# A change to a kernel

A Trainium2 kernel in Tile for eight cores. Each change is traced through the code before it is run; then its result is given, and at the end why.

## The inputs

From the reference program:

~~~python
kernel_name = 'mk_adaln_d1_jaxref_r8_41a9a2'
_drawn_inputs = setup_float32
def setup_float32(seed: int=0):
    np.random.seed(seed)
    _w = jnp.asarray
    def _L0_attn_setup():
        import jax, jax.numpy as jnp
        import numpy as np
        NUM_HEADS = 16
        key = jax.random.key(0)
        k1, k2, k3 = jax.random.split(key, 3)
        B, S, H = (2, 256, 256)
        x = jax.random.normal(k1, (B, S, H), dtype=jnp.float32)
        lim_qkv = (6.0 / (H + 3 * H)) ** 0.5
        lim_out = (6.0 / (H + H)) ** 0.5
        Wqkv = jax.random.uniform(k2, (3 * H, H), jnp.float32, -lim_qkv, lim_qkv)
        bqkv = jnp.zeros((3 * H,), jnp.float32)
        Wout = jax.random.uniform(k3, (H, H), jnp.float32, -lim_out, lim_out)
        bout = jnp.zeros((H,), jnp.float32)
        return {'x': x, 'Wqkv': Wqkv, 'bqkv': bqkv, 'Wout': Wout, 'bout': bout}
    _L0_attn_in = _L0_attn_setup()
    def _L0_ffn_setup():
        import jax, jax.numpy as jnp
        import numpy as np
        E, H, I = (8, 256, 512)
        TOP_K = 1
        B, S = (1, 256)
        key = jax.random.key(0)
        ks = jax.random.split(key, 7)
        std = 0.02
        return {'hidden_states': jax.random.normal(ks[0], (B, S, H), dtype=jnp.float32), 'router_w': jax.random.normal(ks[1], (E, H), dtype=jnp.float32) * std, 'gate_up_proj': jax.random.normal(ks[2], (E, H, 2 * I), dtype=jnp.float32) * std, 'down_proj': jax.random.normal(ks[3], (E, I, H), dtype=jnp.float32) * std, 'shared_gate_w': jax.random.normal(ks[4], (H, I), dtype=jnp.float32) * std, 'shared_up_w': jax.random.normal(ks[5], (H, I), dtype=jnp.float32) * std, 'shared_down_w': jax.random.normal(ks[6], (I, H), dtype=jnp.float32) * std}
    _L0_ffn_in = _L0_ffn_setup()
    _L0_c = _w((lambda *s: np.random.randn(*s).astype(np.float32) * 0.05)(4, 256))
    _L0_wmod = _w((lambda *s: np.random.randn(*s).astype(np.float32) * 0.05)(256, 6 * 256) * 256 ** (-0.5))
    _d = {'L0_attn_x': _L0_attn_in['x'], 'L0_attn_Wqkv': _L0_attn_in['Wqkv'], 'L0_attn_bqkv': _L0_attn_in['bqkv'], 'L0_attn_Wout': _L0_attn_in['Wout'], 'L0_attn_bout': _L0_attn_in['bout'], 'L0_ffn_router_w': _L0_ffn_in['router_w'], 'L0_ffn_gate_up_proj': _L0_ffn_in['gate_up_proj'], 'L0_ffn_down_proj': _L0_ffn_in['down_proj'], 'L0_ffn_shared_gate_w': _L0_ffn_in['shared_gate_w'], 'L0_ffn_shared_up_w': _L0_ffn_in['shared_up_w'], 'L0_ffn_shared_down_w': _L0_ffn_in['shared_down_w'], 'L0_c': _L0_c, 'L0_wmod': _L0_wmod}
    _x0 = _d['L0_attn_x']
    _d['L0_attn_x'] = jax.random.normal(jax.random.fold_in(jax.random.key(0), 1), (4, 512, 256), dtype=_x0.dtype)
    del _x0
    return _d
def setup_float32(seed=0):
    import zlib
    import numpy as np
    out = dict(_drawn_inputs(seed))
    spreads = {'L0_attn_bqkv': (0.0, 0.309), 'L0_attn_bout': (0.0, 0.332)}
    factors = {'L0_ffn_router_w': 8.0,
     'L0_ffn_gate_up_proj': 8.0,
     'L0_ffn_down_proj': 8.0,
     'L0_ffn_shared_gate_w': 8.0,
     'L0_ffn_shared_up_w': 8.0,
     'L0_ffn_shared_down_w': 8.0}
    for name, (base, spread) in spreads.items():
        noise = np.random.default_rng([zlib.crc32(name.encode()), seed]).standard_normal(out[name].shape)
        drawn = base * np.exp(spread * noise) if base else spread * noise
        out[name] = jnp.asarray(drawn.astype(out[name].dtype))
    for name, factor in factors.items():
        out[name] = (out[name] * factor).astype(out[name].dtype)
    return out
def setup_inputs():
    return {k: jnp.asarray(v).astype(jnp.bfloat16) for k, v in setup_float32(0).items()}
~~~

## The kernel

This version passes the check below. Parts that the changes do not touch are left out, as marked.

~~~python
from concourse import bass, mybir
import concourse.tile as tile
from concourse.libnrt import PhysicalAddress, get_dma_mask_from_physical, logical_to_physical_core_id
F32 = mybir.dt.float32
I32 = mybir.dt.int32
BF = mybir.dt.bfloat16
H16 = mybir.dt.float16
ACT = mybir.ActivationFunctionType
ALU = mybir.AluOpType
AX = mybir.AxisListType
ET = mybir.EngineType
SAFE_HI = 1.1420073898156842e26
SAFE_LO = 8.756510762696521e-27
def input_shard_spec():
    b = ("core_a", "core_b")
    return {
        "L0_attn_x": (b, None, None),
        "L0_c": (b, None),
    }
def kernel(tc, ins, outs):
    nc = tc.nc
    x_d = ins["L0_attn_x"]
# ... lines 23 to 35 left out
    V, A, P, G, S = nc.vector, nc.scalar, nc.tensor, nc.gpsimd, nc.sync
    import contextlib
    with contextlib.ExitStack() as st:
        cp = st.enter_context(tc.tile_pool(name="const", bufs=1))
        wp = st.enter_context(tc.tile_pool(name="work", bufs=2))
        ps = st.enter_context(tc.psum_pool(name="ps", bufs=1))
        def big(shape, dt, name):
            return ps.tile(shape, dt, tag="big", bufs=2, name=name)
        def ob(shape, dt, name):
            return ps.tile(shape, dt, tag="ob", bufs=2, name=name)
        def sm(shape, dt, name):
            return ps.tile(shape, dt, tag="sm", bufs=2, name=name)
        def T(shape, dt, name):
            return cp.tile(shape, dt, name=name)
# ... lines 50 to 55 left out
        A.dma_start(out=xt[:, 0:2], in_=xr[:, 0:2])
# ... lines 57 to 108 left out
        ones_h = T([128, 128], H16, "ones_h")
# ... lines 110 to 117 left out
        G.affine_select(out=idf[:], in_=idf[:], pattern=[[-1, 128]], compare_op=ALU.not_equal, fill=1.0, base=0, channel_multiplier=1)
        G.affine_select(out=mask2[:], in_=mask2[:], pattern=[[1, 2], [2, 64]], compare_op=ALU.is_ge, fill=0.0, base=0, channel_multiplier=-1)
        G.affine_select(out=Mc[:], in_=Mc[:], pattern=[[-16, 8]], compare_op=ALU.is_ge, fill=0.0, base=0, channel_multiplier=1)
        G.affine_select(out=Mc[:], in_=Mc[:], pattern=[[16, 8]], compare_op=ALU.is_ge, fill=0.0, base=15, channel_multiplier=-1)
        PN = [T([128, 16, 128], BF, "PN0"), T([128, 16, 128], BF, "PN1")]
        Va = T([128, 4, 16, 17], H16, "Va")
        iota_s = T([128, 8, 64], H16, "iota_s")
        iota_p = T([128, 4], F32, "iota_p")
        e256 = T([128, 8], H16, "e256")
        def pool_consts():
            G.memset(Va[:, :, :, 16:17], 1.0)
            G.memset(PN[0][:, :, 0:64], 0.0)
            G.iota(iota_s[:], pattern=[[256, 8], [1, 64]], base=0, channel_multiplier=0, allow_small_or_imprecise_dtypes=True)
            for hf in range(2):
                G.iota(iota_p[hf * 64:(hf + 1) * 64, :], pattern=[[512, 4]], base=256 * hf, channel_multiplier=1, allow_small_or_imprecise_dtypes=True)
            G.iota(e256[:], pattern=[[2, 8]], base=0, channel_multiplier=0, allow_small_or_imprecise_dtypes=True)
            G.affine_select(out=tri[:], in_=tri[:], pattern=[[1, 128]], compare_op=ALU.is_gt, fill=0.0, base=0, channel_multiplier=-1)
            G.memset(PN[1][:, :, 0:64], 0.0)
# ... lines 136 to 139 left out
        def keep_warm(p, n):
            for _ in range(n):
                P.matmul(p[:, 0:512], lhsT=warm[:, 0:128], rhs=warm[:], start=True, stop=True)
# ... lines 143 to 159 left out
        def bn(t):
            V.bn_stats(st1[:, t, :], xt[:, t, :])
        def ag(t):
            V.bn_aggr(mv1[:, t, :], st1[:, t, :])
        def rstd1(hf):
            r = rs1[:, 2 * hf:2 * hf + 2]
            A.activation(r, mv1[:, 2 * hf:2 * hf + 2, 1], ACT.Ln, bias=eps[:])
        def rstd1b(hf):
            r = rs1[:, 2 * hf:2 * hf + 2]
            A.activation(r, r, ACT.Exp, scale=-0.5)
        def ln_z(hf):
            for t in (2 * hf, 2 * hf + 1):
                V.tensor_scalar(z1[:, t, :], xt[:, t, :], mv1[:, t, 0:1], rs1[:, t:t + 1], ALU.subtract, ALU.mult)
        def ln_T(hf):
            pp = []
            for k in range(2):
                p = ob([128, 256], H16, "hTp")
                for i in range(2):
                    P.transpose(p[:, i * 128:(i + 1) * 128], z1[:, 2 * hf + i, k * 128:(k + 1) * 128], idh[:])
                pp.append(p)
            return pp
        def ln_evac(hf, pp):
            sl = slice(256 * hf, 256 * hf + 256)
            V.tensor_scalar(hT[:, 0, sl], pp[0][:], mA[:, 2:3], mA[:, 0:1], ALU.mult, ALU.add)
            if hf:
                V.tensor_scalar(hT[:, 1, sl], pp[1][:], mA[:, 3:4], mA[:, 1:2], ALU.mult, ALU.add)
            else:
                A.activation(hT[:, 1, sl], pp[1][:], ACT.Identity, scale=mA[:, 3:4], bias=mA[:, 1:2])
        def modcols(base, name):
            p = sm([128, 4], F32, name + "_p")
            for i in range(4):
                for k in range(2):
                    P.matmul(p[:, i:i + 1], lhsT=wm[:, k, base + 128 * i: base + 128 * (i + 1)], rhs=schl[:, 0, k:k + 1], start=(k == 0), stop=(k == 1 and i < 2))
                if i >= 2:
                    P.matmul(p[:, i:i + 1], lhsT=ones_b[:], rhs=orow[:, 0:1], start=False, stop=True)
            m = T([128, 4], F32, name)
            A.copy(m[:], p[:])
            return m
        def wtrans(src, j0, name):
            p = sm([128, 2, 256], BF, name)
            for k in range(2):
                for j in range(2):
                    P.transpose(p[:, k, j * 128:(j + 1) * 128], src[:, j0 + j, k * 128:(k + 1) * 128], idb[:])
            return p
        bq16 = T([128, 256], H16, "bq16")
        wqkT = T([128, 2, 2, 256], H16, "wqkT")
        wvT = T([128, 2, 256], H16, "wvT")
        bn(0)
        bn(1)
        V.tensor_scalar(ce[:], ce[:], 1.0, None, ALU.add)
        ag(0)
        ag(1)
        V.reciprocal(cr[:], ce[:])
        rstd1(0)
        rstd1b(0)
        A.copy(Mh[:], Mc[:].unsqueeze(2).to_broadcast([128, 8, 128]))
        V.tensor_tensor(scf[:], pc[:], cr[:], ALU.mult)
        rwT = T([128, 2, 8], F32, "rwT")
        V.tensor_copy(schl[:, 0, :], scf[:])
        ln_z(0)
        V.tensor_tensor(schl[:, 1, :], scf[:], schl[:, 0, :], ALU.subtract)
        mA = modcols(0, "mA")
        ppa = ln_T(0)
# ... lines 223 to 226 left out
        V.tensor_scalar(wqkT[:, 0], pq[:], 0.25, None, ALU.mult)
        A.copy(wqkT[:, 1], pk[:])
        prw = ob([128, 2, 8], BF, "prw")
        for k in range(2):
            P.transpose(prw[:, k, :], rw[:, k * 128:(k + 1) * 128], idb[0:8, 0:8])
# ... lines 232 to 238 left out
        V.tensor_copy(mask[:], mask2[:, bass.ds(par_v, 1), :].rearrange("p a m -> p (a m)"))
        Qc = [T([128, 2, 128], H16, "Qc0"), T([128, 2, 128], H16, "Qc1")]
        Qm = [T([128, 2, 8, 128], H16, "Qm0"), T([128, 2, 8, 128], H16, "Qm1")]
        KT = [T([128, 2, 256], H16, "KT0"), T([128, 2, 256], H16, "KT1")]
        def q_mm(hf):
            p = sm([128, 2, 128], F32, "qp")
            for g in range(2):
                for k in range(2):
                    own = hT[:, k, 256 * hf:256 * hf + 256].rearrange("p (i two) -> p two i", two=2)[:, bass.ds(par_p, 1)].rearrange("p a i -> p (a i)")
                    P.matmul(p[:, g, :], lhsT=wqkT[:, 0, k, 128 * g:128 * g + 128], rhs=own, start=(k == 0), stop=False)
                P.matmul(p[:, g, :], lhsT=bq16[:, 128 * g:128 * g + 128], rhs=ones_b[:], start=False, stop=True)
            return p
        def k_mm(hf):
            p = sm([128, 2, 256], F32, "kp")
            for g in range(2):
                for k in range(2):
                    P.matmul(p[:, g, :], lhsT=wqkT[:, 1, k, 128 * g:128 * g + 128], rhs=hT[:, k, 256 * hf:256 * hf + 256], start=(k == 0), stop=(k == 1))
            return p
        def v_mm(hf):
            p = sm([128, 2, 256], F32, "vp")
            for i in range(2):
                kb = 2 * hf + i
                for k in range(2):
                    P.matmul(p[:, i, :], lhsT=hT[:, k, kb * 128:(kb + 1) * 128], rhs=wvT[:, k, :], start=(k == 0), stop=(k == 1))
            return p
        def v_evac(hf, p):
            V.tensor_tensor(Va[:, 2 * hf:2 * hf + 2, :, 0:16], p[:].rearrange("p i (h d) -> p i h d", d=16),
                            bv[:].rearrange("p (h d) -> p h d", d=16).unsqueeze(1).to_broadcast([128, 2, 16, 16]), ALU.add)
        def q_expand(hf, g):
            V.tensor_tensor(Qm[hf][:, g], Mh[:], Qc[hf][:, g].unsqueeze(1).to_broadcast([128, 8, 128]), ALU.mult)
        PTs = {}
        def sc_mm(t, kb, g):
            p = big([128, 2, 512], F32, "s")
            kt = KT[kb // 2]
            for i in range(2):
                gg = i if g is None else g
                r = Qm[t][:, gg, :, 64:128] if g is None else Qm[t][:, gg, 4 * i:4 * i + 4, :]
                P.matmul(p[:, i, :], lhsT=kt[:, gg, (kb % 2) * 128:(kb % 2) * 128 + 128], rhs=r, start=True, stop=True)
            return p
        def exp_(t, kb, g, p):
            if g is None:
                A.activation(PN[t][:, :, 64:128], p[:].rearrange("p g (h m) -> p (g h) m", m=64), ACT.Exp)
                return
            pt = PTs[t, kb, g] = T([128, 8, 128], BF, f"PT{t}{kb}{g}")
            A.activation(pt[:], p[:].rearrange("p i (h m) -> p (i h) m", m=128), ACT.Exp)
        def mask_(t, kb, g):
            if g is None:
                v = PN[t][:, :, 64:128]
                (G if t else V).tensor_tensor(v, v, mask[:].unsqueeze(1).to_broadcast([128, 16, 64]), ALU.mult)
            elif kb == 2 * t:
                v = PTs[t, kb, g][:, :, 0:64]
                V.tensor_tensor(v, v, mask[:].unsqueeze(1).to_broadcast([128, 8, 64]), ALU.mult)
# ... lines 291 to 293 left out
        def pv_mm(t, kb, g):
            hs = range(16) if g is None else range(8 * g, 8 * g + 8)
            us = U1 if t else U0
            for h in hs:
                l = PN[t][:, h, :] if g is None else PTs[t, kb, g][:, h % 8, :]
                P.matmul(O[t][:, 17 * h:17 * h + 17], lhsT=l, rhs=Va[:, kb, h, :], start=((t, kb, g) == us[0] and h == hs[0]), stop=((t, kb, g) == us[-1] and h == hs[-1]))
        sps = {}
# ... lines 301 to 303 left out
        gcol = T([128, 4], F32, "gcol")
        dgb = T([128, 2, 128], H16, "dgb")
        dmb = T([128, 4, 128], H16, "dmb")
        dbo = T([128, 2, 128], H16, "dbo")
        gb = T([128, 256], F32, "gb")
        wos = T([128, 2, 256], H16, "wos")
        woT = T([128, 2, 256], H16, "woT")
        sdg = T([128, 4, 256], BF, "sdg")
        srow = T([128, 512], H16, "srow")
        wr = T([128, 2, 25], F32, "wr")
        w2 = T([128, 2, 8], F32, "w2")
# ... lines 315 to 320 left out
        lgb = T([128, 2, 8], F32, "lgb")
        sbr, cbr = srow[:, 0:256], srow[:, 256:512]
        def split3(dst, src, name):
            r = T([128, 2, 8], F32, name + "r")
            V.tensor_copy(dst[:, 0], src)
            yield
            V.tensor_tensor(r[:], src, dst[:, 0], ALU.subtract)
            yield
            V.tensor_copy(dst[:, 1], r[:])
            yield
            V.tensor_tensor(dst[:, 2], r[:], dst[:, 1], ALU.subtract)
        def m_wr():
            for k in range(2):
                G.tensor_scalar(wr[:, k, 0:8], rwT[:, k], mB[:, 2 + k:3 + k], None, ALU.mult)
                G.tensor_scalar(wr[:, k, 8:16], rwT[:, k], mB[:, k:k + 1], None, ALU.mult)
        def m_wr2():
            for k in range(2):
                G.tensor_scalar(wr[:, k, 16:24], wr[:, k, 0:8], gv[:, 4 + k:5 + k], None, ALU.mult)
            G.tensor_copy(wr[:, :, 24], gv[:, 4:6])
        def m_xoT():
            p = ob([128, 2, 256], BF, "pxr")
            for k in range(2):
                for t in range(2):
                    P.transpose(p[:, k, 128 * t:128 * t + 128], xo[:, t, k * 128:(k + 1) * 128], idb[:])
            return p
        def m_w2():
            p = sm([128, 25], F32, "pcl")
            for k in range(2):
                P.matmul(p[:], lhsT=ones_f[:], rhs=wr[:, k], start=(k == 0), stop=(k == 1))
            return p
        def m_w2b(p):
            for k in range(2):
                V.scalar_tensor_tensor(w2[:, k], p[:, 0:8], -1.0 / 256.0, wr[:, k, 0:8], ALU.mult, ALU.add)
            V.tensor_scalar(b8[:], p[:, 0:8], p[:, 24:25], -1.0 / 256.0, ALU.mult, ALU.mult)
            V.tensor_copy(c8[:], p[:, 8:16])
            V.tensor_tensor(b8[:], b8[:], p[:, 16:24], ALU.add)
        def m_M():
            p = sm([128, 2, 8], F32, "pM")
            for k in range(2):
                n = 0
                for j in range(2):
                    for i in range(3):
                        P.matmul(p[:, k], lhsT=wos[:, j, 128 * k:128 * k + 128], rhs=w23[:, i, j], start=(n == 0), stop=(n == 5))
                        n += 1
            return p
        def m_gates():
            p = big([128, 10], F32, "pgm")
            for i in range(4):
                for k in range(2):
                    P.matmul(p[:, i:i + 1], lhsT=wm[:, k, 768 + 128 * i:896 + 128 * i], rhs=schl[:, 0, k:k + 1], start=(k == 0), stop=(k == 1 and i < 2))
                if i >= 2:
                    P.matmul(p[:, i:i + 1], lhsT=ones_b[:], rhs=orow[:, 0:1], start=False, stop=True)
            for j in range(4):
                base = (512, 640, 1280, 1408)[j]
# ... lines 375 to 379 left out
            for j in range(2):
                P.matmul(p[:, 8 + j:9 + j], lhsT=bor[:, 128 * j:128 * j + 128], rhs=ones_b[:, 0:1], start=True, stop=True)
            return p
        def m_gates2(p):
            A.copy(mg[:], p[:])
        def m_gates3():
            m_wr()
            G.tensor_scalar(gs[:], gv[:, 0:4], 0.0, 2.0, ALU.is_ge, ALU.mult)
            G.tensor_scalar(gs[:], gs[:], -1.0, None, ALU.add)
            G.tensor_tensor(gcol[:], gv[:, 0:4], gs[:], ALU.mult)
            G.tensor_scalar(gcol[:], gcol[:], 0.25, None, ALU.max)
            G.tensor_tensor(gcol[:], gcol[:], gs[:], ALU.mult)
            G.tensor_tensor(gv[:, 4:6], gv[:, 4:6], gcol[:, 0:2], ALU.mult)
            m_wr2()
            for j in range(2):
                G.tensor_scalar(wos[:, j], wo[:, j], gcol[:, j:j + 1], None, ALU.mult)
            for j in range(2):
                G.tensor_scalar(dbo[:, j], idh[:], gv[:, 4 + j:5 + j], None, ALU.mult)
            for j in range(4):
                G.tensor_scalar(dmb[:, j], idh[:], mB[:, j:j + 1], None, ALU.mult)
        def m_dgb():
            for j in range(2):
                G.tensor_scalar(dgb[:, j], idh[:], gcol[:, 2 + j:3 + j], None, ALU.mult)
        def m_gb():
            p = sm([128, 256], F32, "pgb")
            for j in range(2):
                P.matmul(p[:, 128 * j:128 * j + 128], lhsT=ones_h[:], rhs=dgb[:, j], start=True, stop=True)
            return p
        def m_gb2(p):
            A.copy(gb[:], p[:])
        def m_sdg():
            G.tensor_tensor(sdg[:], sdn[:], gb[:].unsqueeze(1).to_broadcast([128, 4, 256]), ALU.mult)
        def m_rows():
            p = big([128, 512], F32, "prow")
            for j in range(4):
                P.matmul(p[:, 128 * j:128 * j + 128], lhsT=ones_h[:], rhs=dmb[:, j], start=True, stop=True)
            return p
        def m_wo():
            p = sm([128, 2, 256], H16, "pw")
            for k in range(2):
                for j in range(2):
                    P.transpose(p[:, k, j * 128:(j + 1) * 128], wos[:, j, k * 128:(k + 1) * 128], idh[:])
            V.tensor_copy(woT[:], p[:])
        x1 = T([128, 2, 256], F32, "x1")
        h2 = T([128, 2, 256], BF, "h2")
        h2T = T([128, 2, 256], BF, "h2T")
        oh = T([128, 2, 8], BF, "oh")
        lgm = T([128, 2], F32, "lgm")
        rcp = T([128, 2, 16], F32, "rcp")
        at = T([128, 2, 16, 16], H16, "at")
        atT = T([128, 2, 2, 128], H16, "atT")
        z2 = T([128, 2, 256], H16, "z2")
        h2a = T([128, 2, 256], H16, "h2a")
        mv = T([128, 2, 2], F32, "mv")
        s2 = T([128, 2, 6], F32, "s2")
        rs = T([128, 2], F32, "rs")
        pst = {}
        def p_norm(t):
            o = O[t][:, 0:272].rearrange("p (h d) -> p h d", d=17)
            V.reciprocal(rcp[:, t], o[:, :, 16])
            V.tensor_tensor(at[:, t], o[:, :, 0:16], rcp[:, t].unsqueeze(2).to_broadcast([128, 16, 16]), ALU.mult)
        def p_tr(t, pool):
            pt = pool([128, 2, 128], H16, "atTp")
            for k in range(2):
                P.transpose(pt[:, k, :], at[:, t].rearrange("p h d -> p (h d)")[:, k * 128:(k + 1) * 128], idh[:])
            pst["atp", t] = pt
            if t == 0 or pool is big:
                V.tensor_copy(atT[:, t], pt[:])
        def p_res(t, px, first=True):
            pst["px", t] = px
            P.matmul(px, lhsT=idb[:], rhs=xo[:, t, :], start=first, stop=False)
            for j in range(2):
                P.matmul(px[:, 128 * j:128 * j + 128], lhsT=ones_h[:], rhs=dbo[:, j], start=False, stop=False)
        def p_out(t):
            px = pst["px", t]
            for k in range(2):
                P.matmul(px, lhsT=atT[:, t, k, :], rhs=woT[:, k, :], start=False, stop=(k == 1))
        def p_st(t):
            V.bn_stats(s2[:, t], pst["px", t])
            V.bn_aggr(mv[:, t], s2[:, t])
        def p_rs(t):
            A.activation(rs[:, t:t + 1], mv[:, t, 1:2], ACT.Ln, bias=eps[:])
            A.activation(rs[:, t:t + 1], rs[:, t:t + 1], ACT.Exp, scale=-0.5)
        def p_z2(t):
            px = pst["px", t]
            V.tensor_scalar(z2[:, t], px, mv[:, t, 0:1], rs[:, t:t + 1], ALU.subtract, ALU.mult)
        nmr = T([128, 1], F32, "nmr")
        def p_nmr():
            V.tensor_scalar(nmr[:], mv[:, 1, 0:1], rs[:, 1:2], -1.0, ALU.mult, ALU.mult)
        def p_z2a():
            A.activation(z2[:, 1], pst["px", 1], ACT.Identity, scale=rs[:, 1:2], bias=nmr[:])
        def p_h2(t):
            p_h2a(t)
            V.tensor_tensor(h2[:, t, :], h2a[:, t], sbr, ALU.add)
        def p_h2a(t):
            V.tensor_tensor(h2a[:, t], z2[:, t], cbr, ALU.mult)
        def p_x1(t):
            A.copy(x1[:, t, :], pst["px", t])
        def p_hT(t, pool):
            p = pool([128, 2, 128], BF, "h2Tp")
            for k in range(2):
                P.transpose(p[:, k, :], h2[:, t, k * 128:(k + 1) * 128], idb[:])
            return p
        def p_hT2(t, p):
            if t:
                V.tensor_copy(h2T[:, :, t * 128:(t + 1) * 128], p[:])
            else:
                A.copy(h2T[:, :, t * 128:(t + 1) * 128], p[:])
        def p_lg(t):
            p_lgx(t, sm([128, 8], F32, "pl")[:], True)
            p_lga(t)
        def p_lgx(t, pl, first):
            pst["pl", t] = pl
            n = 0
            for k in range(2):
                for i in range(3):
                    P.matmul(pl, lhsT=xoT[:, k, t * 128:(t + 1) * 128], rhs=w23[:, i, k], start=(first and n == 0), stop=False)
                    n += 1
        def p_lga(t):
            n = 0
            for k in range(2):
                for i in range(3):
                    P.matmul(pst["pl", t], lhsT=atT[:, t, k, :], rhs=M3[:, i, k], start=False, stop=(n == 5))
                    n += 1
        def p_lgb(t):
            V.tensor_tensor(lgb[:, t], pst["pl", t], b8[:], ALU.add)
        def p_logit(t):
            V.scalar_tensor_tensor(lgt[:, t], lgb[:, t], rs[:, t:t + 1], c8[:], ALU.mult, ALU.add)
        def p_max(t):
            V.tensor_reduce(lgm[:, t:t + 1], lgt[:, t], AX.X, ALU.max)
        def p_oh(t):
            V.tensor_scalar(oh[:, t, :], lgt[:, t], lgm[:, t:t + 1], None, ALU.is_ge)
        sid = T([128, 2], F32, "sid")
        srk = T([128, 2, 8], F32, "srk")
        sc = T([128, 2], F32, "sc")
        D = T([128, 2, 512], BF, "D")
        sidb = T([128, 2, 128], H16, "sidb")
        def rank(t):
            p = pst["pcs", t] = sm([128, 8], F32, "pcs")
            if t:
                P.matmul(p[:], lhsT=ones_b[:], rhs=oh[:, 0, :], start=True, stop=False)
            P.matmul(p[:], lhsT=ones_h[:], rhs=e256[:], start=(t == 0), stop=False)
            P.matmul(p[:], lhsT=tri[:], rhs=oh[:, t, :], start=False, stop=True)
        def rank2(t):
            V.scalar_tensor_tensor(srk[:, t], pst["pcs", t][:], 0.0, oh[:, t], ALU.add, ALU.mult, accum_out=sid[:, t:t + 1])
        def score(t):
            A.activation(sc[:, t:t + 1], lgm[:, t:t + 1], ACT.Tanh, scale=0.5)
        def score2(t):
            V.tensor_scalar(sc[:, t:t + 1], sc[:, t:t + 1], 0.5, 0.5, ALU.mult, ALU.add)
        def mkD(t):
            (V if t else G).tensor_scalar(D[:, t, :], iota_s[:].rearrange("p e r -> p (e r)"), sid[:, t:t + 1], sc[:, t:t + 1], ALU.is_equal, ALU.mult)
        qp = q_mm(0)
        kp = k_mm(0)
        rstd1(1)
        A.copy(Qc[0][:, 0], qp[:, 0])
        rstd1b(1)
        A.copy(Qc[0][:, 1], qp[:, 1])
        A.copy(KT[0][:], kp[:])
        q_expand(0, 0)
        gp = m_gates()
        m_gates2(gp)
        sps[0] = sc_mm(*units[0])
        exp_(*units[0], sps[0])
        ln_z(1)
        ppb = ln_T(1)
        q_expand(0, 1)
# ... lines 546 to 550 left out
        def ex(u):
            exp_(*units[u], sps[u])
        def sc_(u):
            sps[u] = sc_mm(*units[u])
        def pv_(u):
            pv_mm(*units[u])
        def mk(u):
            mask_(*units[u])
# ... lines 559 to 561 left out
        O = [ob([128, 512], F32, "O0"), ob([128, 512], F32, "O1")]
# ... lines 563 to 596 left out
        for _ in split3(M3, pM[:], "M"):
            pass
        p_norm(0)
        mk(5)
        ex(7)
        sc_(9)
        mk(7)
        m_dgb()
        pv_(3)
        m_wo()
        pv_(4)
        p_tr(0, sm)
        mk(6)
        ex(8)
        px0 = ob([128, 256], F32, "px0")
        p_res(0, px0[:])
        pv_(5)
        p_out(0)
        p_st(0)
        pv_(6)
        pv_(7)
        ex(9)
        pv_(8)
        p_rs(0)
        pv_(9)
        sact = T([128, 4, 256], BF, "sact")
        sil = T([128, 4, 256], BF, "sil")
        xs = T([128, 2, 512], BF, "xs")
        wsc = T([128, 2], F32, "wsc")
        def warm_big(n):
            keep_warm(shp[0][:].rearrange("p w f n -> p (w f n)"), n)
        p_lg(0)
        pr = m_rows()
        A.copy(srow[:], pr[:])
        shp = [big([128, 2, 4, 128], F32, "sh0")]
        warm_big(1)
        p_norm(1)
        fa = T([128, 32], F32, "fa")
        fc = T([128, 32], F32, "fc")
        fi = T([128, 2], I32, "fi")
        fb = T([128, 34], BF, "fb")
        rc32 = rcp[:].rearrange("p t h -> p (t h)")
        G.tensor_scalar(fa[:], rc32, SAFE_LO, None, ALU.is_ge)
        G.tensor_scalar(fc[:], rc32, SAFE_HI, None, ALU.is_le)
        G.tensor_tensor(fa[:], fa[:], fc[:], ALU.mult)
        G.tensor_scalar(fb[:, 0:32], fa[:], -1.0, 1.0, ALU.mult, ALU.add)
        p_tr(1, sm)
        px1 = ob([128, 256], F32, "px1")
        p_lgb(0)
        p_z2(0)
        p_x1(0)
        p_res(1, px1[:])
        warm_big(1)
        V.tensor_copy(atT[:, 1], pst["atp", 1][:])
        p_out(1)
        p_logit(0)
        p_lgx(1, sm([128, 8], F32, "pl1")[:], True)
        p_lga(1)
        p_max(0)
        A.activation(wsc[:, 0:1], lgm[:, 0:1], ACT.Exp, scale=-1.0)
        p_oh(0)
        V.bn_stats(s2[:, 1], pst["px", 1])
        rank(0)
        warm_big(3)
        p_h2a(0)
        V.bn_aggr(mv[:, 1], s2[:, 1])
        p_rs(1)
        p_lgb(1)
        gbp = m_gb()
        V.tensor_scalar(wsc[:, 0:1], wsc[:, 0:1], 1.0, None, ALU.add)
        rank2(0)
        V.reciprocal(sc[:, 0:1], wsc[:, 0:1])
        mkD(0)
        V.tensor_tensor(h2[:, 0, :], h2a[:, 0], sbr, ALU.add)
        warm_big(3)
        p_nmr()
        p_logit(1)
        p_z2a()
        p_max(1)
        A.activation(wsc[:, 1:2], lgm[:, 1:2], ACT.Exp, scale=-1.0)
        p_oh(1)
        rank(1)
        m_gb2(gbp)
        hp = p_hT(0, sm)
        p_hT2(0, hp)
        p_x1(1)
        A.preload_act_table_set("silu_and_others")
        p_h2a(1)
        V.tensor_scalar(wsc[:, 1:2], wsc[:, 1:2], 1.0, None, ALU.add)
        V.tensor_tensor(h2[:, 1, :], h2a[:, 1], sbr, ALU.add)
        V.reciprocal(sc[:, 1:2], wsc[:, 1:2])
        rank2(1)
        mkD(1)
        def sh_gu(t, ws=(0, 1)):
            p = shp[t]
            sl = slice(t * 128, (t + 1) * 128)
            for w in ws:
                for f in range(4):
                    for k in range(2):
                        P.matmul(p[:, w, f], lhsT=sgu[:, k, w, f * 128:(f + 1) * 128], rhs=h2T[:, k, sl], start=(k == 0), stop=(k == 1))
        def sh_act(t):
            sl = slice(t * 128, (t + 1) * 128)
            A.activation(sil[:, :, sl], shp[t][:, 0], ACT.Silu)
            V.tensor_tensor(sact[:, :, sl], sil[:, :, sl], shp[t][:, 1], ALU.mult)
        sh_gu(0, (0,))
        hp = p_hT(1, sm)
        p_hT2(1, hp)
        pxs = [ob([128, 512], F32, "pxs0"), ob([128, 512], F32, "pxs1")]
        for t in range(2):
            for k in range(2):
                P.matmul(pxs[k][:], lhsT=h2[:, t, k * 128:(k + 1) * 128], rhs=D[:, t, :], start=(t == 0), stop=(t == 1))
        sh_gu(0, (1,))
        for c in range(2):
            V.tensor_copy(xs[:, 0, 256 * c:256 * c + 256], pxs[0][:, 256 * c:256 * c + 256])
            A.copy(xs[:, 1, 256 * c:256 * c + 256], pxs[1][:, 256 * c:256 * c + 256])
        V.tensor_copy(fi[:], sid[:])
        V.tensor_copy(sidb[:], sid[:].unsqueeze(2).to_broadcast([128, 2, 128]))
        V.tensor_scalar(fi[:], fi[:], 192, None, ALU.bitwise_and)
        srf = T([128, 256], F32, "srf")
        DT = T([128, 4, 256], BF, "DT")
        def mkDT(pr_):
            G.tensor_scalar(DT[:, pr_, :], srf[:], iota_p[:, pr_:pr_ + 1], None, ALU.is_equal)
        Y = [ob([128, 256], F32, "Y0"), ob([128, 256], F32, "Y1")]
        act = T([128, 8, 4, 64], BF, "act")
        ysb = T([128, 4, 256], BF, "ysb")
        def ex_gu(pr_):
            p = ex_mm(pr_)
            ex_act(pr_, p)
        def ex_mm(pr_):
            p = big([128, 2, 8, 64], F32, "eg")
            for i in range(2):
                e = 2 * pr_ + i
                for f in range(8):
                    for k in range(2):
                        P.matmul(p[:, i, f, :], lhsT=gu[:, e, k, f * 128:(f + 1) * 128], rhs=xs[:, k, 64 * e:64 * e + 64], start=(k == 0), stop=(k == 1))
            return p
        def ex_act(pr_, p):
            sl = wp.tile([128, 2, 4, 64], BF, name="sl")
            n = 2 if pr_ == 3 else 1
            for i in range(n):
                A.activation(sl[:, i:i + 3 - n], p[:, i:i + 3 - n, 0:4, :], ACT.Silu)
            for i in range(n):
                V.tensor_tensor(act[:, 2 * pr_ + i:2 * pr_ + i + 3 - n], sl[:, i:i + 3 - n], p[:, i:i + 3 - n, 4:8, :], ALU.mult)
        def ex_dn(pr_):
            py = sm([128, 256], F32, "py")
            for i in range(2):
                e = 2 * pr_ + i
                for f in range(4):
                    P.matmul(py[64 * i:64 * i + 64, :], lhsT=act[:, e, f, :], rhs=dn[:, e, f, :], start=(f == 0), stop=(f == 3), tile_position=(0, 64 * i))
            V.tensor_tensor(ysb[:, pr_, :], py[:], gb[:], ALU.mult)
        def ex_sc(pr_):
            for t in range(2):
                ex_sc1(pr_, t)
        def ex_sc1(pr_, t):
            P.matmul(Y[t][:], lhsT=DT[:, pr_, t * 128:(t + 1) * 128], rhs=ysb[:, pr_, :], start=False, stop=(pr_ == 3))
        eg0 = ex_mm(0)
        sh_act(0)
        ex_act(0, eg0)
        V.tensor_copy(fb[:, 32:34], fi[:])
        psr = sm([128, 2, 128], F32, "psr")
        for t in range(2):
            P.matmul(psr[:, t, :], lhsT=sidb[:, t, :], rhs=idh[:], start=True, stop=True)
        A.copy(srf[:], psr[:].rearrange("p t i -> p (t i)"))
        m_sdg()
        for pr_ in range(4):
            mkDT(pr_)
        shp.append(big([128, 2, 4, 128], F32, "sh1"))
        sh_gu(1)
        sh_act(1)
        ex_gu(1)
        pfl = sm([1, 34], F32, "pfl")
        P.matmul(pfl[:], lhsT=ones_b[:, 0:1], rhs=fb[:], start=True, stop=True)
        ffl = T([1, 1], F32, "ffl")
        flag_t = T([1, 1], I32, "flag_t")
        V.tensor_reduce(ffl[:], pfl[:], AX.X, ALU.add)
        ex_dn(0)
        V.tensor_copy(flag_t[:], ffl[:])
# ... lines 774 to 788 left out
        def slow():
# ... lines 790 to 798 left out
            for t in range(2):
                for h in range(16):
                    g = h // 8
                    p = big([128, 512], F32, "ss")
                    for kb in range(2):
                        P.matmul(p[:, 256 * kb:256 * kb + 256], lhsT=Qm[t][:, g, h % 8, :], rhs=KT[kb][:, g, :], start=True, stop=True)
                    V.tensor_tensor(sm_s[:], p[:], mneg[:, t, bass.ds(par_v, 1), :].rearrange("p a k -> p (a k)"), ALU.add)
                    V.tensor_reduce(sm_m[:], sm_s[:], AX.X, ALU.max)
                    V.tensor_scalar(sm_m[:], sm_m[:], -1.0, None, ALU.mult)
                    A.activation(sm_p[:], sm_s[:], ACT.Exp, bias=sm_m[:])
                    pt = sm([128, 4, 128], BF, "st")
                    for kb in range(4):
                        P.transpose(pt[:, kb, :], sm_p[:, 128 * kb:128 * kb + 128], idb[:])
                    V.tensor_copy(sm_t[:], pt[:])
                    po = sm([128, 17], F32, "so")
                    for kb in range(4):
                        P.matmul(po[:], lhsT=sm_t[:, kb, :], rhs=Va[:, kb, h, :], start=(kb == 0), stop=(kb == 3))
                    V.reciprocal(sm_r[:], po[:, 16:17])
                    V.tensor_scalar(at[:, t, h, :], po[:, 0:16], sm_r[:], None, ALU.mult)
            for t in range(2):
                p_tr(t, big)
                p_res(t, big([128, 256], F32, "spx")[:])
                p_out(t)
                p_st(t)
                p_rs(t)
                p_lg(t)
                p_lgb(t)
                p_logit(t)
                p_max(t)
                p_oh(t)
                p_z2(t)
                p_h2(t)
                p_x1(t)
                p_hT2(t, p_hT(t, sm))
                score(t)
                score2(t)
            yt = T([128, 2, 256], F32, "yt")
            de = T([128, 8], F32, "de")
            dg = T([128, 128], BF, "dg")
            dx = T([128, 2, 256], BF, "dx")
            ds_ = T([128, 4, 256], BF, "ds")
            da = T([128, 4, 256], BF, "da")
            for e in range(9):
                if e < 8:
                    px_ = sm([128, 2, 256], F32, "dpx")
                    for t in range(2):
                        V.tensor_scalar(de[:], oh[:, t, :], sc[:, t:t + 1], None, ALU.mult)
                        V.tensor_scalar(dg[:], idf[:], de[:, e:e + 1], None, ALU.mult)
                        for k in range(2):
                            P.matmul(px_[:, k, 128 * t:128 * t + 128], lhsT=h2[:, t, k * 128:(k + 1) * 128], rhs=dg[:], start=True, stop=True)
                    V.tensor_copy(dx[:], px_[:])
                x_, wd = (dx, dn[:, e]) if e < 8 else (h2T, sdn[:])
                ph = [big([128, 4, 256], F32, "dpg"), big([128, 4, 256], F32, "dpu")]
                for w in range(2):
                    for f in range(4):
                        for k in range(2):
                            wl = gu[:, e, k, 512 * w + 128 * f:512 * w + 128 * f + 128] if e < 8 else sgu[:, k, w, 128 * f:128 * f + 128]
                            P.matmul(ph[w][:, f, :], lhsT=wl, rhs=x_[:, k, :], start=(k == 0), stop=(k == 1))
                A.activation(ds_[:], ph[0][:], ACT.Silu)
# ... lines 858 to 861 left out
            for t in range(2):
                V.tensor_tensor(yt[:, t], Y[t][:], gb[:], ALU.mult)
                V.tensor_tensor(x1[:, t], yt[:, t], x1[:, t], ALU.add)
                V.memset(Y[t][:], 0.0)
        mine = T([128, 2, 256], BF, "mine")
        every = T([128, 2, 8, 256], BF, "every")
        with tc.collective(replica_groups=[list(range(8))], shared_outs=[every[:]], sems=2) as cc:
            with tc.If(flag > 0, preferred_fallthrough_block=False):
                slow()
            for t in range(2):
                V.tensor_tensor(mine[:, t, :], Y[t][:], x1[:, t, :], ALU.add)
            ov = out_d.rearrange("b (t p h) d -> p t b h d", p=128, h=2)
            with tc.If(pid == 0):
                for t in range(2):
                    S.dma_start(out=ov[:, t, 0, 0], in_=mine[:, t])
            for arm in tc.SwitchCoreId([ET.Pool], n=512):
                rank_ = arm.logical % 8
                root = arm.logical - rank_
                def phys(lg):
                    return logical_to_physical_core_id(lg, arm.node_id_4, trn_type="TRN2")
                pa = PhysicalAddress.from_phys(phys(root))
                for t in range(2):
# ... lines 884 to 895 left out
~~~

## The check

Each version is built for the chip and then run in the instruction-level simulator with its race detector on. The run must end, and the outputs must be finite and agree with the reference within bounds. A version can fail by a data race, a semaphore race, a deadlock, NaN or inf, wrong values, a read of memory that it has not written, or a refusal by the build. The simulator fills memory that was never written with NaN and refuses most reads of bytes that still belong to an earlier tile. Tile gives a tile its slot at its first write; tiles of one tag take their slots in the order in which the code first writes them, while other ready work may be reordered; a deadlock over slots is found when the kernel is built.

## Change 1, to the kernel above

~~~diff
--- before.py
+++ after.py
@@ -400,19 +400,14 @@
         def m_dgb():
             for j in range(2):
                 G.tensor_scalar(dgb[:, j], idh[:], gcol[:, 2 + j:3 + j], None, ALU.mult)
-        def m_gb():
-            p = sm([128, 256], F32, "pgb")
-            for j in range(2):
-                P.matmul(p[:, 128 * j:128 * j + 128], lhsT=ones_h[:], rhs=dgb[:, j], start=True, stop=True)
-            return p
-        def m_gb2(p):
-            A.copy(gb[:], p[:])
         def m_sdg():
             G.tensor_tensor(sdg[:], sdn[:], gb[:].unsqueeze(1).to_broadcast([128, 4, 256]), ALU.mult)
         def m_rows():
-            p = big([128, 512], F32, "prow")
+            p = big([128, 768], F32, "prow")
             for j in range(4):
                 P.matmul(p[:, 128 * j:128 * j + 128], lhsT=ones_h[:], rhs=dmb[:, j], start=True, stop=True)
+            for j in range(2):
+                P.matmul(p[:, 512 + 128 * j:640 + 128 * j], lhsT=ones_h[:], rhs=dgb[:, j], start=True, stop=True)
             return p
         def m_wo():
             p = sm([128, 2, 256], H16, "pw")
@@ -429,7 +424,7 @@
         at = T([128, 2, 16, 16], H16, "at")
         atT = T([128, 2, 2, 128], H16, "atT")
         z2 = T([128, 2, 256], H16, "z2")
-        h2a = T([128, 2, 256], H16, "h2a")
+        h2a = T([128, 2, 256], F32, "h2a")
         mv = T([128, 2, 2], F32, "mv")
         s2 = T([128, 2, 6], F32, "s2")
         rs = T([128, 2], F32, "rs")
@@ -437,6 +432,9 @@
         def p_norm(t):
             o = O[t][:, 0:272].rearrange("p (h d) -> p h d", d=17)
             V.reciprocal(rcp[:, t], o[:, :, 16])
+            p_norm2(t)
+        def p_norm2(t):
+            o = O[t][:, 0:272].rearrange("p (h d) -> p h d", d=17)
             V.tensor_tensor(at[:, t], o[:, :, 0:16], rcp[:, t].unsqueeze(2).to_broadcast([128, 16, 16]), ALU.mult)
         def p_tr(t, pool):
             pt = pool([128, 2, 128], H16, "atTp")
@@ -460,19 +458,12 @@
         def p_rs(t):
             A.activation(rs[:, t:t + 1], mv[:, t, 1:2], ACT.Ln, bias=eps[:])
             A.activation(rs[:, t:t + 1], rs[:, t:t + 1], ACT.Exp, scale=-0.5)
-        def p_z2(t):
-            px = pst["px", t]
-            V.tensor_scalar(z2[:, t], px, mv[:, t, 0:1], rs[:, t:t + 1], ALU.subtract, ALU.mult)
-        nmr = T([128, 1], F32, "nmr")
-        def p_nmr():
-            V.tensor_scalar(nmr[:], mv[:, 1, 0:1], rs[:, 1:2], -1.0, ALU.mult, ALU.mult)
-        def p_z2a():
-            A.activation(z2[:, 1], pst["px", 1], ACT.Identity, scale=rs[:, 1:2], bias=nmr[:])
+        def p_hm(t):
+            V.scalar_tensor_tensor(h2a[:, t], pst["px", t], mv[:, t, 0:1], cbr, ALU.subtract, ALU.mult)
+        def p_zs(t):
+            A.activation(z2[:, t], h2a[:, t], ACT.Identity, scale=rs[:, t:t + 1])
         def p_h2(t):
-            p_h2a(t)
-            V.tensor_tensor(h2[:, t, :], h2a[:, t], sbr, ALU.add)
-        def p_h2a(t):
-            V.tensor_tensor(h2a[:, t], z2[:, t], cbr, ALU.mult)
+            V.tensor_tensor(h2[:, t, :], z2[:, t], sbr, ALU.add)
         def p_x1(t):
             A.copy(x1[:, t, :], pst["px", t])
         def p_hT(t, pool):
@@ -481,10 +472,7 @@
                 P.transpose(p[:, k, :], h2[:, t, k * 128:(k + 1) * 128], idb[:])
             return p
         def p_hT2(t, p):
-            if t:
-                V.tensor_copy(h2T[:, :, t * 128:(t + 1) * 128], p[:])
-            else:
-                A.copy(h2T[:, :, t * 128:(t + 1) * 128], p[:])
+            V.tensor_copy(h2T[:, :, t * 128:(t + 1) * 128], p[:])
         def p_lg(t):
             p_lgx(t, sm([128, 8], F32, "pl")[:], True)
             p_lga(t)
@@ -512,6 +500,7 @@
         sid = T([128, 2], F32, "sid")
         srk = T([128, 2, 8], F32, "srk")
         sc = T([128, 2], F32, "sc")
+        wsc = T([128, 2], F32, "wsc")
         D = T([128, 2, 512], BF, "D")
         sidb = T([128, 2, 128], H16, "sidb")
         def rank(t):
@@ -527,7 +516,7 @@
         def score2(t):
             V.tensor_scalar(sc[:, t:t + 1], sc[:, t:t + 1], 0.5, 0.5, ALU.mult, ALU.add)
         def mkD(t):
-            (V if t else G).tensor_scalar(D[:, t, :], iota_s[:].rearrange("p e r -> p (e r)"), sid[:, t:t + 1], sc[:, t:t + 1], ALU.is_equal, ALU.mult)
+            (V if t else G).tensor_scalar(D[:, t, :], iota_s[:].rearrange("p e r -> p (e r)"), sid[:, t:t + 1], wsc[:, t:t + 1], ALU.is_equal, ALU.divide)
         qp = q_mm(0)
         kp = k_mm(0)
         rstd1(1)
@@ -611,7 +600,10 @@
         px0 = ob([128, 256], F32, "px0")
         p_res(0, px0[:])
         pv_(5)
+        pl0 = sm([128, 8], F32, "pl")
+        p_lgx(0, pl0[:], True)
         p_out(0)
+        p_lga(0)
         p_st(0)
         pv_(6)
         pv_(7)
@@ -619,18 +611,21 @@
         pv_(8)
         p_rs(0)
         pv_(9)
+        p_lgb(0)
         sact = T([128, 4, 256], BF, "sact")
         sil = T([128, 4, 256], BF, "sil")
         xs = T([128, 2, 512], BF, "xs")
-        wsc = T([128, 2], F32, "wsc")
         def warm_big(n):
             keep_warm(shp[0][:].rearrange("p w f n -> p (w f n)"), n)
-        p_lg(0)
         pr = m_rows()
-        A.copy(srow[:], pr[:])
         shp = [big([128, 2, 4, 128], F32, "sh0")]
         warm_big(1)
-        p_norm(1)
+        V.reciprocal(rcp[:, 1], O[1][:, 0:272].rearrange("p (h d) -> p h d", d=17)[:, :, 16])
+        p_logit(0)
+        p_norm2(1)
+        A.copy(srow[:], pr[:, 0:512])
+        p_max(0)
+        p_oh(0)
         fa = T([128, 32], F32, "fa")
         fc = T([128, 32], F32, "fc")
         fi = T([128, 2], I32, "fi")
@@ -642,51 +637,44 @@
         G.tensor_scalar(fb[:, 0:32], fa[:], -1.0, 1.0, ALU.mult, ALU.add)
         p_tr(1, sm)
         px1 = ob([128, 256], F32, "px1")
-        p_lgb(0)
-        p_z2(0)
+        A.activation(wsc[:, 0:1], lgm[:, 0:1], ACT.Exp, scale=-1.0)
+        A.copy(gb[:], pr[:, 512:768])
+        p_res(1, px1[:])
+        V.tensor_copy(atT[:, 1], pst["atp", 1][:])
+        rank(0)
+        warm_big(1)
+        G.tensor_scalar(wsc[:, 0:1], wsc[:, 0:1], 1.0, None, ALU.add)
+        p_out(1)
+        rank2(0)
+        mkD(0)
+        p_hm(0)
         p_x1(0)
-        p_res(1, px1[:])
-        warm_big(1)
-        V.tensor_copy(atT[:, 1], pst["atp", 1][:])
-        p_out(1)
-        p_logit(0)
         p_lgx(1, sm([128, 8], F32, "pl1")[:], True)
         p_lga(1)
-        p_max(0)
-        A.activation(wsc[:, 0:1], lgm[:, 0:1], ACT.Exp, scale=-1.0)
-        p_oh(0)
-        V.bn_stats(s2[:, 1], pst["px", 1])
-        rank(0)
-        warm_big(3)
-        p_h2a(0)
-        V.bn_aggr(mv[:, 1], s2[:, 1])
+        p_zs(0)
+        warm_big(4)
+        p_st(1)
         p_rs(1)
         p_lgb(1)
-        gbp = m_gb()
-        V.tensor_scalar(wsc[:, 0:1], wsc[:, 0:1], 1.0, None, ALU.add)
-        rank2(0)
-        V.reciprocal(sc[:, 0:1], wsc[:, 0:1])
-        mkD(0)
-        V.tensor_tensor(h2[:, 0, :], h2a[:, 0], sbr, ALU.add)
-        warm_big(3)
-        p_nmr()
+        p_hm(1)
+        p_zs(1)
+        p_x1(1)
         p_logit(1)
-        p_z2a()
         p_max(1)
+        p_h2(0)
         A.activation(wsc[:, 1:2], lgm[:, 1:2], ACT.Exp, scale=-1.0)
         p_oh(1)
+        warm_big(2)
         rank(1)
-        m_gb2(gbp)
-        hp = p_hT(0, sm)
-        p_hT2(0, hp)
-        p_x1(1)
+        hp = p_hT(0, ob)
+        p_h2(1)
+        V.tensor_scalar(wsc[:, 1:2], wsc[:, 1:2], 1.0, None, ALU.add)
         A.preload_act_table_set("silu_and_others")
-        p_h2a(1)
-        V.tensor_scalar(wsc[:, 1:2], wsc[:, 1:2], 1.0, None, ALU.add)
-        V.tensor_tensor(h2[:, 1, :], h2a[:, 1], sbr, ALU.add)
-        V.reciprocal(sc[:, 1:2], wsc[:, 1:2])
+        hp1 = p_hT(1, sm)
         rank2(1)
         mkD(1)
+        p_hT2(0, hp)
+        p_hT2(1, hp1)
         def sh_gu(t, ws=(0, 1)):
             p = shp[t]
             sl = slice(t * 128, (t + 1) * 128)
@@ -698,17 +686,14 @@
             sl = slice(t * 128, (t + 1) * 128)
             A.activation(sil[:, :, sl], shp[t][:, 0], ACT.Silu)
             V.tensor_tensor(sact[:, :, sl], sil[:, :, sl], shp[t][:, 1], ALU.mult)
-        sh_gu(0, (0,))
-        hp = p_hT(1, sm)
-        p_hT2(1, hp)
         pxs = [ob([128, 512], F32, "pxs0"), ob([128, 512], F32, "pxs1")]
         for t in range(2):
             for k in range(2):
                 P.matmul(pxs[k][:], lhsT=h2[:, t, k * 128:(k + 1) * 128], rhs=D[:, t, :], start=(t == 0), stop=(t == 1))
-        sh_gu(0, (1,))
+        sh_gu(0, (0,))
         for c in range(2):
-            V.tensor_copy(xs[:, 0, 256 * c:256 * c + 256], pxs[0][:, 256 * c:256 * c + 256])
-            A.copy(xs[:, 1, 256 * c:256 * c + 256], pxs[1][:, 256 * c:256 * c + 256])
+            V.tensor_copy(xs[:, 0, 128 * c:128 + 384 * c], pxs[0][:, 128 * c:128 + 384 * c])
+            A.copy(xs[:, 1, 128 * c:128 + 384 * c], pxs[1][:, 128 * c:128 + 384 * c])
         V.tensor_copy(fi[:], sid[:])
         V.tensor_copy(sidb[:], sid[:].unsqueeze(2).to_broadcast([128, 2, 128]))
         V.tensor_scalar(fi[:], fi[:], 192, None, ALU.bitwise_and)
@@ -750,6 +735,7 @@
         def ex_sc1(pr_, t):
             P.matmul(Y[t][:], lhsT=DT[:, pr_, t * 128:(t + 1) * 128], rhs=ysb[:, pr_, :], start=False, stop=(pr_ == 3))
         eg0 = ex_mm(0)
+        sh_gu(0, (1,))
         sh_act(0)
         ex_act(0, eg0)
         V.tensor_copy(fb[:, 32:34], fi[:])
@@ -826,7 +812,8 @@
                 p_logit(t)
                 p_max(t)
                 p_oh(t)
-                p_z2(t)
+                p_hm(t)
+                p_zs(t)
                 p_h2(t)
                 p_x1(t)
                 p_hT2(t, p_hT(t, sm))
~~~

### Trace

1. Hunks in order.
 - `m_gb`/`m_gb2` go. `m_rows` makes `prow` [128, 768] F32 on tag `big` and adds two matmuls from `dgb` into columns 512:768.
 - `h2a` becomes F32.
 - `p_norm` is split so that `p_norm2` can be called alone.
 - `p_z2`, `nmr`, `p_nmr`, `p_z2a` and `p_h2a` give way to `p_hm` (vector, PSUM to `h2a`) and `p_zs` (scalar, `h2a` to `z2`); `p_h2` adds `sbr` to `z2`.
 - `p_hT2` always copies on vector.
 - `wsc` is created earlier; `mkD` divides by `wsc` instead of multiplying by `sc`.
 - Main body: `pl0` (tag `sm`) moves before `p_out(0)`; logits, `rank(0)`, `mkD(0)` and `gb` are reordered; `hp` moves to tag `ob`, `hp1` stays on `sm`.
 - `sh_gu(0, ...)` moves after `pxs` and after `eg0`; the `xs` copies split at 128 instead of 256.
 - `slow` calls `p_hm`, `p_zs`.

2. `prow`: 768 × 4 = 3072 bytes, so two banks. Tag `big` already holds `big([128, 2, 512], F32)`, 4096 bytes, so the slot size is unchanged. The four old matmuls fill bytes 0 to 2047. The new ones write columns 512:640 (j=0) and 640:768 (j=1), wholly in the second bank, each `start=True, stop=True`. A later start clears bits but not data, as the Trainium skill's PSUM page states, and nothing accumulates here. `dgb` is written by `m_dgb()`, called before `pv_(3)`, well ahead of `pr = m_rows()`.

3. Is `gb` read before it is written? The writer is now `A.copy(gb[:], pr[:, 512:768])`. The printed readers are `m_sdg()`, `ex_dn` and `slow`, all later in the code. Column 128j of the new region carries `gcol[:, 2 + j]` broadcast through `ones_h`, the same product as the removed `m_gb`. The value is the same.

4. Slots of `big` (two). First writes: s8, s9, `prow`, `sh0`, `eg0`, `sh1`. `prow` takes s8's slot after `ex(8)`. `sh0`, first written by `warm_big(1)`, takes s9's after `ex(9)`. `eg0` needs `prow` released, meaning both the `srow` and `gb` copies; on scalar these precede everything `eg0` depends on. Could `sh_gu(0, (1,))` after `eg0` block? `sh0` keeps its own slot until `sh_act(0)`, and `eg0` sits in the other; neither waits for the other. `sh1` then waits for `sh0`'s readers in `sh_act(0)`, whose matmuls were issued earlier on tensor. The queue advances.

5. Slots of `sm` (two). New order: `pw`, `atTp0`, `pl0`, `atTp1`, `pcs0`, `pl1`, `pcs1`, `hp1`, `psr`.
 - `pl0` takes `pw`'s slot after the `woT` copy.
 - `atTp1` takes `atTp0`'s, free after the copy inside `p_tr(0, sm)`.
 - `pcs0` takes `pl0`'s, free after `p_lgb(0)`, which comes after `pv_(9)` and before `p_logit(0)`.
 - `pl1` takes `atTp1`'s, free after `V.tensor_copy(atT[:, 1], ...)`.
 - `pcs1` needs `rank2(0)`; `hp1` needs `p_lgb(1)`; `psr` needs `rank2(1)`.
 
 Each release is a vector instruction written before the tensor instruction that needs it, and none of those vector instructions needs a later tensor one: `rank2(0)` needs `rank(0)` only; `p_lgb(1)` needs `p_lga(1)` only. No cycle is found.

6. Slots of `ob` (two). `O0`, `O1`, `px0`, `px1`, `hp`, `pxs0`, `pxs1`. `px1` needs `O1` free: the reciprocal and `p_norm2(1)` read it before. `hp` needs `px0` free: `p_st(0)`, `p_hm(0)`, `p_x1(0)` precede. `pxs0` needs `px1` free: `p_st(1)`, `p_hm(1)`, `p_x1(1)`. `pxs1` needs `p_hT2(0, hp)`, on vector behind `mkD(1)`. Does `mkD(1)` wait for anything in `pxs`? It needs `sid`, from `rank2(1)` on `pcs1`, and `wsc`; tensor issues `rank(1)` before `hp`. `hp1` also precedes `pxs` on tensor and needs `h2[:, 1]`, written by `p_h2(1)` before `rank2(1)`. This order closes.

7. Scalar against vector order. Scalar: `p_rs(0)`, `srow`, exp of `lgm[0]`, `gb`, `p_x1(0)`, `p_zs(0)`, `p_rs(1)`, `p_zs(1)`, `p_x1(1)`, exp of `lgm[1]`, preload. Vector: reciprocal, `p_logit(0)` (needs `p_rs(0)`), `p_norm2(1)`, `p_max(0)`, `p_oh(0)`, the `atT` copy, `rank2(0)`, `p_hm(0)` (needs `srow`), `p_st(1)`, `p_lgb(1)`, `p_hm(1)`, `p_logit(1)` (needs `p_rs(1)`), `p_max(1)`, `p_h2(0)` (needs `p_zs(0)`), and so on. Every arrow points backwards in the code. The last Exp stands before the silu preload.

8. Early `p_lgx(0, pl0[:], True)`: it reads `xoT` and `w23`. Their writers are in left-out lines; the printed text from the `split3(M3, ...)` loop down to the old `p_lg(0)` holds no write of either, so they are written before the new place as well. `p_lga(0)` reads `atT[:, 0]`, copied in `p_tr(0, sm)`, and `M3`, exhausted from `split3` before. The group starts at n=0 and stops at n=5 of `p_lga`. Between them `p_out(0)` writes `px0`, another tile and so another bank, and leaves these bits alone.

9. Arithmetic of `p_hm`/`p_zs`: `h2a = (px - mean) * cbr`; `z2 = rs * h2a`; `h2 = z2 + sbr`. The old chain was `((px - mean) * rs) * cbr + sbr`, equal up to rounding, with `h2a` now F32. `p_hm` takes one PSUM tensor (`px`) and one SBUF tensor (`cbr`), so the Trainium skill's limit of one PSUM tensor input on VectorE holds. `cbr` is `srow[:, 256:512]`, copied from `pr[:, 0:512]`. `p_zs` has a pointer scale, and its input and output are both SBUF.

10. `p_hm(0)` on vector and `p_x1(0)` on scalar read the same bank of `px0`. Could they collide? Tile serialises two engines on one bank of one tensor, and `p_z2` with `p_x1` needed that too. They are ordered.

11. `mkD`: `is_equal` then `divide` by `wsc`. `wsc = 1 + exp(-lgm)`, so 1/`wsc` is the old `sc`, and 0 divided by a value of at least 1 is 0. Both pointer scalars are F32. `wsc[:, 0:1]` is raised by 1 on GpSimd, then `mkD(0)` reads it there; `wsc[:, 1:2]` is raised on vector before `mkD(1)`. Is `divide` legal on both engines? The Trainium skill describes a hardware divide ALU op for VectorE; for GpSimd it does not say. This stays an open risk. `sc` has no printed reader left except in `slow`, which writes it by `score` and `score2`.

12. `xs` copies: c=0 gives 0:128, c=1 gives 128:512. All 512 columns are covered once. `ex_mm(0)` reads 0:128, `ex_mm(3)` reads 384:512.

13. `sh0` after the warm-up: `keep_warm` writes columns 0:512, exactly the w=0 bank, later rewritten by `sh_gu(0, (0,))` with start at k=0 for each f. The w=1 bank is written by `sh_gu(0, (1,))` before `sh_act(0)` reads both. `h2T` for t=0 is in place by `p_hT2(0, hp)`.

14. `fa` reads all of `rcp`; `rcp[:, 1]` comes from the separate reciprocal printed above it. In `slow`, `p_st` and `p_rs` precede `p_hm`, and `p_hm` reads `spx` before that `big` tile is reused. `slow` is partly left out; its printed part is consistent. `h2a` grows by 1024 bytes per partition and `nmr` disappears; the total cannot be formed.

15. Weighing: slot cycles, unwritten reads and values all closed. The riskiest new access is `p_hT(0, ob)` taking `px0`'s slot, closed by `p_hm(0)` and `p_x1(0)` standing ahead of it. The remaining doubt is a build refusal over `divide` on GpSimd. The forecast is that the version passes.

Verdict before the run: it passes the check (chance of passing: 79 in 100).

### Result

The version was refused by the build.

~~~text
AssertionError: tensor_scalar on nc.gpsimd: op0=is_equal and op1=divide must each be one of bypass, add, subtract, mult, max, min, is_equal, is_gt, is_ge, is_le, is_lt, the Pool engine's TENSOR_SCALAR op set (neuron-cc: NCC_IXCG966 "Instruction engine check failed (Pool)"; a bit-vector op pair is a Vector-engine-only form there, NCC_IBIR766). not_equal and the bit-vector ops run on nc.vector.tensor_scalar; divide, pow, mod and abs_max on neither engine's tensor_scalar
~~~

## Trying a fix

Step 11 left this open for GpSimd: `mkD(0)` pairs op0=is_equal with op1=divide on Pool, outside the message's set. The message bars divide on both engines' tensor_scalar, so `mkD(1)` on vector would fail too. Taking the reciprocal of `wsc` into `sc` inside `mkD` and multiplying cures both.

~~~diff
--- before.py
+++ after.py
@@ -517,5 +517,6 @@
             V.tensor_scalar(sc[:, t:t + 1], sc[:, t:t + 1], 0.5, 0.5, ALU.mult, ALU.add)
         def mkD(t):
-            (V if t else G).tensor_scalar(D[:, t, :], iota_s[:].rearrange("p e r -> p (e r)"), sid[:, t:t + 1], wsc[:, t:t + 1], ALU.is_equal, ALU.divide)
+            V.reciprocal(sc[:, t:t + 1], wsc[:, t:t + 1])
+            (V if t else G).tensor_scalar(D[:, t, :], iota_s[:].rearrange("p e r -> p (e r)"), sid[:, t:t + 1], sc[:, t:t + 1], ALU.is_equal, ALU.mult)
         qp = q_mm(0)
         kp = k_mm(0)
~~~

The pair is_equal and mult is the one the passing kernel used on both engines, and no other printed line divides. The reciprocal stands behind the increment of `wsc`, which waits only for an earlier Exp, so no wait cycle arises; no space is added. `slow` still rewrites `sc` itself. The remaining risk is a second fault in the reordered slots or the early `p_lgx(0, ...)`, which the refusal could have hidden. Chance of passing: 85 in 100.

The patched version passed the check.

The run confirms that the reciprocal on vector and the pair is_equal and mult on both engines pass the build and the check in `mkD`; the patched version was not run on a chip. The patch cures the fault. It gives up the change's direct use of `wsc`: each `mkD` again needs a vector reciprocal first, and `mkD(0)` on GpSimd waits for it. The reciprocals could also stand at the call sites, each ahead of `rank2`, whose result they do not read.

## Why change 1 failed

The deciding rule comes from the message: an engine's `tensor_scalar` takes only its own set of operations, whatever the engine's ALU can do elsewhere. Before the change, `V.reciprocal(sc[:, 0:1], wsc[:, 0:1])` and its twin for tile 1 did the division as instructions of their own, so `mkD` had only to multiply. The refusal of `mkD(1)` rests on the message's text; no run built that call alone.

On a chip. The build refuses this version, so no program exists and nothing reaches a chip.

The trace in hindsight. Step 11 went wrong. It asked "Is `divide` legal on both engines?" and leaned on "a hardware divide ALU op for VectorE". The Trainium skill's VectorE page ties `DIV_START`/`DIVIDE` to `Reciprocal`, which is another instruction than `tensor_scalar`. For GpSimd the step left "an open risk", and step 15 named `divide` as the remaining doubt for that engine only and still forecast a pass.

The printed code gave a warning short of proof. The printed GpSimd `tensor_scalar` calls of the kernel before the change use only `mult`, `add`, `max`, `is_ge`, `is_le` and `is_equal`. `ALU.divide` was the one operation new to the file as printed.

Step 4 says that on scalar the `srow` and `gb` copies precede everything `eg0` depends on, which is too strong. `p_rs(0)` stands before both, the exp of `lgm[:, 0:1]` stands before the `gb` copy, and `eg0` depends on them through `h2` and `D`. The step's close stands, since the two copies wait for nothing from `eg0` and come before the `xs` copies that it reads. The patched version keeps this order of slots and passed.

To carry over. When a change gives `tensor_scalar` an ALU op that no printed `tensor_scalar` call uses on the same engine, or moves such a call to another engine, check each of its ops against the op set of every engine that the call can pick. An ALU op that serves `Reciprocal` does not show that `tensor_scalar` accepts it.
